# A change to a kernel

A Trainium2 kernel in raw Bass for eight cores. Each change is traced through the code before it is run; then its result is given, and at the end why.

## The inputs

From the reference program:

~~~python
kernel_name = 'mk_seq_postln_d1_jaxref_2048_3afae4'
def setup_inputs(seed: int = 0):
    np.random.seed(seed)
    _w = jnp.asarray
    def _L0_attn_setup():
        import jax, jax.numpy as jnp
        import numpy as np
        DIM = 2048
        N_HEADS = 32
        N_KV_HEADS = 8
        HEAD_DIM = 64
        REPEATS = N_HEADS // N_KV_HEADS
        SLIDING_WINDOW = 1024
        EPS = 1e-06
        B, T = (2, 2048)
        def _alibi_slopes(n):
            r = 2.0 ** (-8.0 / n)
            return jnp.asarray([r ** i for i in range(n)], dtype=jnp.float32)
        def _rms_norm(x, w, eps):
            var = jnp.mean(x * x, axis=-1, keepdims=True)
            return x * jax.lax.rsqrt(var + eps) * w
        key = jax.random.key(seed)
        ks = jax.random.split(key, 6)
        s = 0.02
        return {'x': jax.random.normal(ks[0], (B, T, DIM), jnp.float32), 'wq': jax.random.normal(ks[1], (N_HEADS * HEAD_DIM, DIM), jnp.float32) * s, 'wk': jax.random.normal(ks[2], (N_KV_HEADS * HEAD_DIM, DIM), jnp.float32) * s, 'wv': jax.random.normal(ks[3], (N_KV_HEADS * HEAD_DIM, DIM), jnp.float32) * s, 'wo': jax.random.normal(ks[4], (DIM, N_HEADS * HEAD_DIM), jnp.float32) * s, 'q_norm_w': jnp.ones((N_HEADS * HEAD_DIM,), jnp.float32), 'k_norm_w': jnp.ones((N_KV_HEADS * HEAD_DIM,), jnp.float32)}
    _L0_attn_in = _L0_attn_setup()
    def _L0_ffn_setup():
        import jax, jax.numpy as jnp
        import numpy as np
        NUM_EXPERTS = 8
        TOP_K = 2
        ROUTED_SCALE = 1.0
        D_MODEL = 2048
        D_FFN = 1408
        key = jax.random.key(seed)
        ks = jax.random.split(key, 8)
        s = 0.02
        return {'hidden_states': jax.random.normal(ks[0], (2, 1024, D_MODEL), jnp.float32), 'gate_w': jax.random.normal(ks[1], (NUM_EXPERTS, D_MODEL), jnp.float32) * s, 'w_gate': jax.random.normal(ks[2], (NUM_EXPERTS, D_MODEL, D_FFN), jnp.float32) * s, 'w_up': jax.random.normal(ks[3], (NUM_EXPERTS, D_MODEL, D_FFN), jnp.float32) * s, 'w_down': jax.random.normal(ks[4], (NUM_EXPERTS, D_FFN, D_MODEL), jnp.float32) * s, 'sw_gate': jax.random.normal(ks[5], (D_MODEL, D_FFN), jnp.float32) * s, 'sw_up': jax.random.normal(ks[6], (D_MODEL, D_FFN), jnp.float32) * s, 'sw_down': jax.random.normal(ks[7], (D_FFN, D_MODEL), jnp.float32) * s}
    _L0_ffn_in = _L0_ffn_setup()
    _d = {
        "L0_attn_x": _L0_attn_in["x"],
        "L0_attn_wq": _L0_attn_in["wq"],
        "L0_attn_wk": _L0_attn_in["wk"],
        "L0_attn_wv": _L0_attn_in["wv"],
        "L0_attn_wo": _L0_attn_in["wo"],
        "L0_attn_q_norm_w": _L0_attn_in["q_norm_w"],
        "L0_attn_k_norm_w": _L0_attn_in["k_norm_w"],
        "L0_ffn_gate_w": _L0_ffn_in["gate_w"],
        "L0_ffn_w_gate": _L0_ffn_in["w_gate"],
        "L0_ffn_w_up": _L0_ffn_in["w_up"],
        "L0_ffn_w_down": _L0_ffn_in["w_down"],
        "L0_ffn_sw_gate": _L0_ffn_in["sw_gate"],
        "L0_ffn_sw_up": _L0_ffn_in["sw_up"],
        "L0_ffn_sw_down": _L0_ffn_in["sw_down"],
    }
    _x0 = _d["L0_attn_x"]
    _d["L0_attn_x"] = jax.random.normal(jax.random.fold_in(jax.random.key(seed), 1), (1, 8192, 2048), dtype=_x0.dtype)
    del _x0
    return _d
~~~

## The kernel

This version passes the check below. Parts that the changes do not touch are left out, as marked.

~~~python
import numpy as np
from contextlib import ExitStack
import concourse.bacc as bacc
import concourse.bass as bass
import concourse.mybir as mybir
from concourse.bass import IndirectOffsetOnAxis as IOA
from concourse.bass_utils import run_bass_kernel_spmd
F32 = mybir.dt.float32
BF16 = mybir.dt.bfloat16
I32 = mybir.dt.int32
AF = mybir.ActivationFunctionType
ALU = mybir.AluOpType
AX = mybir.AxisListType
NCORE = 8
TC = 1024
TEXT = 2048
D = 2048
NH = 32
NKV = 8
DH = 64
WIN = 1024
DFF = 1408
NE = 8
NT = TC // 128
NS = TEXT // 128
ND = D // 128
NF = DFF // 128
SLOPES = [float(2.0 ** (-0.25 * h)) for h in range(NH)]
ARENA_BYTES = 211968
NI = NE + 3
CAP = 512
NSLOT = NI * CAP
MAINS = list(range(NE))
SPILLS = list(range(NE, NI))
ORDER = [0, 1, 2, 8, 3, 4, 9, 5, 6, 10, 7]
NPRE0, NPRE1, NPRE2 = 8, 32, 36
PRE_GU = [(e, NF - 1) for e in range(NE)] + [(e, 5) for e in range(2, NE)]
NPRE = 4 * NE + len(PRE_GU)
RT_W = 304
RT_COLS = ((0, 64), (64, 128), (128, 136), (136, 160), (160, 184), (184, 298))
R_MKB, R_DL, R_POS, R_PKI, R_SPI, R_CNT = 21, 22, 37, 53, 73, 83
class Tick:
    def __init__(self, sem):
        self.sem = sem
        self.n = 0
    def up(self):
        self.n += 1
        return self.sem
def build_nc():
    nc = bacc.Bacc("TRN2", target_bir_lowering=False)
    st = ExitStack()
    def din(n, s):
        return nc.dram_tensor(n, s, F32, kind="ExternalInput").ap()
    def dtmp(n, s):
        return nc.dram_tensor(n, s, BF16, kind="Internal").ap()
    XT = din("xt", [NS, 128, D])
    XO = din("xo", [TC, D])
    WKT = din("wkt", [128, ND * 512])
    WVT = din("wvt", [128, ND * 512])
    WQT = din("wqt", [128, ND * D])
    WOT = din("wot", [128, ND * D])
    QNW = din("qnw", [128, D])
    KNW = din("knw", [128, 512])
    GWT = din("gwt", [128, ND * NE])
    WGU = din("wgu", [(NE + 1) * NF * 128, 32 * 128])
    WDN = din("wdn", [(NE + 1) * 4 * 128, NF * 512])
    WGU_H = WGU.rearrange("r (h c) -> (r h) c", h=2)
    WDN_Q = WDN.rearrange("r (h c) -> (r h) c", h=4)
    WGU_B = dtmp("wgu_b", [len(PRE_GU), 128, 32 * 128])
    WDN_B = dtmp("wdn_b", [NE, 4, 128, NF * 512])
    KX = din("kx", [6, TEXT])
    QX = din("qx", [NH, 6, TC])
    QXD = dtmp("qx_b", [NH, 6, TC])
    TCON = din("tcon", [NH, TC])
    SELK = din("selk", [NKV, NH])
    MASKS = din("masks", [128, 256])
    LTRI = din("ltri", [128, 128])
    RTAB = din("rtab", [128, RT_W])
    TOKV = nc.dram_tensor("tokv", [128, 32], I32, kind="ExternalInput").ap()
    TABI = nc.dram_tensor("tabi", [NSLOT, 2], I32, kind="ExternalInput").ap()
    TAB = nc.dram_tensor("slot_table", [NSLOT, 2], I32, kind="Internal").ap()
    Y1D = dtmp("y1d", [TC, D])
    PK = dtmp("pk", [2 * TC, D])
    Y1F = nc.dram_tensor("y1_kept", [TC, D], F32, kind="Internal").ap()
    IDF = din("identf", [128, 128])
    Y = nc.dram_tensor("y", [TC, D], F32, kind="ExternalOutput").ap()
    arena = st.enter_context(
        nc.sbuf_tensor("arena", [128, ARENA_BYTES], mybir.dt.uint8))
    abase = nc.lookup_mloc(arena).addr
    def sb(name, off, shape, dtype):
        return nc.alloc_sbuf_tensor_at(name, shape, dtype, offset=abase + off)
    def sem(name):
        return st.enter_context(nc.semaphore(name))
    RA, RB, RC, RD, RE = 10240, 79872, 113664, 146432, 179200
# ... lines 95 to 105 left out
    spidx = sb("spidx", 145408, [128, 3 * (2 * NF + 16)], I32)
    cnt = sb("cnt", 3008, [128, 5 * NI], I32)
# ... lines 108 to 118 left out
    KTA = sb("KTA", RA, [128, NKV * TEXT], BF16)
    VA = sb("VA", 43008, [128, NS * 4 * 192], BF16)
# ... lines 121 to 131 left out
    QTA = [sb(f"QTA{i}", 100352 + 2048 * i, [128, TC], BF16)
           for i in range(4)]
    F = [sb(f"F{i}", 108544 + 2048 * i, [128, TC], BF16) for i in range(4)]
    X = [sb(f"X{i}", 116736 + 4096 * i, [128, TC], F32) for i in range(2)]
    DEN = [sb(f"DEN{i}", 124928 + 4096 * i, [128, TC], F32)
# ... lines 137 to 139 left out
    WO_EARLY = 8
    woT = [sb(f"woT{i}", RE + 4096 * i if i < 8 else 67584 + 4096 * (i - 8),
              [128, D], BF16) for i in range(ND)]
    ACC = [sb(f"ACC{i}", 43008 + 8192 * i if i < 3 else
# ... lines 144 to 165 left out
    hT = [sb(f"hT{i}", 100352 + 1024 * i, [128, CAP], BF16)
          for i in range(NF)]
    Ygt = [sb(f"Ygt{i}", 90112 + 4096 * i, [128, D], BF16) for i in range(2)]
    gs = [sb(f"gs{i}", 98304 + 1024 * i, [128, 512], BF16) for i in range(2)]
    gu = [sb(f"gu{i}", RD + 8192 * i, [128, 32 * 128], BF16)
          for i in range(4)]
    wd = [sb(f"wd{i}", RE + 11264 * i, [128, NF * 512], BF16)
          for i in range(2)]
    sd = [sb(f"sd{i}", (111616, 122880, 134144, 43008)[i], [128, NF * 512],
             BF16) for i in range(4)]
    Dsb = [sb(f"Dsb{i}", (201728, 205824, 59392, 63488)[i], [128, D], BF16)
           for i in range(4)]
# ... lines 178 to 181 left out
    def psum(name, shape, dtype=F32):
        return pst.enter_context(nc.psum_tensor(name, shape, dtype))
# ... lines 184 to 193 left out
    for i in range(3):
        pst.enter_context(nc.psum_tensor(f"skip{i}", [128, TC], F32))
# ... lines 196 to 201 left out
    pG = [psum(f"pG{i}", [128, 512]) for i in range(2)]
    pU = [psum(f"pU{i}", [128, 512]) for i in range(2)]
    pd = [psum(f"pd{i}", [128, 512]) for i in range(3)]
# ... lines 205 to 259 left out
    s_wcx = [sem(f"weights_cast{i}") for i in range(4)]
# ... lines 261 to 280 left out
    s_rd = sem("route_dve")
    s_gu = [sem(f"gate_up_ld{i}") for i in range(4)]
    s_wd = [sem(f"down_ld{i}") for i in range(2)]
    s_sd = [sem(f"shared_down_ld{i}") for i in range(4)]
    s_yk = [sem(f"y1_back{i}") for i in range(4)]
    s_yp = sem("y1_parked")
    s_gt = [sem(f"gathered{i}") for i in range(2)]
    s_gtp = sem("g_transposed")
    s_gev = sem("g_evac")
    s_eg = sem("gate_proj")
    s_eu = sem("up_proj")
    s_es = sem("silu_set")
    s_eh = sem("h_set")
    s_ed = sem("down_proj")
    s_ee = sem("down_evac")
    s_sa = sem("shared_added")
    s_sc = [sem(f"pk_stored{i}") for i in range(4)]
# ... lines 298 to 306 left out
    NP = NI + 1
    MR = 16 * NI
    def v_of(pos, fc):
        return 2 * fc if pos == 0 else 2 * NF + NF * (pos - 1) + fc
    def v_done(k):
        return 2 * (k + 1) if k < NF else k + 1 + NF
    def m_of(pos, q, a):
        return 16 * (pos - 1) + 4 * q + a
    def m_done(d):
        return 4 * (d + 1)
    def y_of(pos):
        return 2 if pos == 1 else pos % 2
    def spilled(pos):
        return pos > 0 and ORDER[pos - 1] >= NE
    def gu_need(k):
        return sum(32 if spilled(i // NF) else 16
                   for i in range(k % 4, k + 1, 4))
    def wd_need(d):
        return sum(64 if spilled(i // 4 + 1) else 16
                   for i in range(d % 2, d + 1, 2))
    def col(pos):
        return 4 * ORDER[pos - 1]
    def transposes(e, pb, src, half):
        for i in range(7):
            dc = 8 * half + i
            e.transpose(pb[:, 128 * i:128 * (i + 1)],
                        src[:, 128 * dc:128 * (dc + 1)], idb[:])
        dc = 8 * half + 7
        return e.transpose(pb[:, 896:1024], src[:, 128 * dc:128 * (dc + 1)],
                           idb[:])
    def kv_of(s):
        return 2 * (s // 8) + s % 2
# ... lines 339 to 351 left out
    def squares(g):
        if g == 0:
            return [(7, 1)]
        if g == 1:
            return [(0, 0)]
        return [(g - 2, 1), (g - 1, 0)]
    def cast_parts(i):
        if i < 4 * NE:
            r = 128 * i
            return WDN_B[i // 4, i % 4], WDN[r:r + 128, :]
        ex, fc = PRE_GU[i - 4 * NE]
        r = 128 * (NF * ex + fc)
        return WGU_B[i - 4 * NE], WGU[r:r + 128, :]
    def pool_casts(e, first, last):
        for i in range(first, min(last, NPRE)):
            if i >= 4:
                e.wait_ge(s_wcx[i % 4], 16 * (i // 4))
            dst, src = cast_parts(i)
            e.dma_start(dst, src).then_inc(s_wcx[i % 4], 16)
    bound = {}
    def load_gu(e, pos, fc):
        k = NF * pos + fc
        b = k % 4
        if k >= 4:
            e.wait_ge(s_eu, v_done(k - 4))
        inst = ORDER[pos - 1] if pos else NE
        if pos and inst >= NE:
            c = 2 * ((inst - NE) * NF + fc)
            for h in range(2):
                e.indirect_dma_start(
                    gu[b][:, 2048 * h:2048 * (h + 1)], None, WGU_H,
                    IOA(spidx[:, c + h:c + h + 1], 0),
                    bounds_check=bound["gu"], oob_is_err=False
                ).then_inc(s_gu[b], 16)
        elif (inst, fc) in PRE_GU:
            i = PRE_GU.index((inst, fc))
            n = 4 * NE + i
            e.wait_ge(s_wcx[n % 4], 16 * (n // 4 + 1))
            e.dma_start(gu[b][:], WGU_B[i]).then_inc(s_gu[b], 16)
        else:
            r = 128 * (NF * inst + fc)
            e.dma_start(gu[b][:], WGU[r:r + 128, :]).then_inc(s_gu[b], 16)
    def load_down(e, pos, q):
        d = 4 * (pos - 1) + q
        b = d % 2
        if d >= 2:
            e.wait_ge(s_ed, m_done(d - 2))
        inst = ORDER[pos - 1]
        if inst >= NE:
            c = 6 * NF + 4 * ((inst - NE) * 4 + q)
            for h in range(4):
                e.indirect_dma_start(
                    wd[b][:, 1408 * h:1408 * (h + 1)], None, WDN_Q,
                    IOA(spidx[:, c + h:c + h + 1], 0),
                    bounds_check=bound["wd"], oob_is_err=False
                ).then_inc(s_wd[b], 16)
        else:
            n = 4 * inst + q
            e.wait_ge(s_wcx[n % 4], 16 * (n // 4 + 1))
            e.dma_start(wd[b][:], WDN_B[inst, q]).then_inc(s_wd[b], 16)
    def load_shared_down(e, q):
        if q == 3:
            e.wait_ge(s_eu, v_of(2, 0))
        r = 128 * (4 * NE + q)
        e.dma_start(sd[q][:], WDN[r:r + 128, :]).then_inc(s_sd[q], 16)
    def gather(e, pos, a):
        g = 4 * (pos - 1) + a
        if g >= 2:
            e.wait_ge(s_gtp, 2 * (g - 1))
        c = col(pos) + a
        e.indirect_dma_start(
            Ygt[a % 2][:], None, Y1D, IOA(idxall[:, 2 * c:2 * c + 1], 0),
            bounds_check=bound["y1"], oob_is_err=False
        ).then_inc(s_gt[a % 2], 16)
    def scatter(e, pos, a):
        e.wait_ge(s_ee, m_of(pos, 3, a) + 1)
        c = col(pos) + a
        e.indirect_dma_start(
            PK, IOA(idxall[:, 2 * c + 1:2 * c + 2], 0), Dsb[a][:], None,
            bounds_check=bound["pk"], oob_is_err=False
        ).then_inc(s_sc[a], 16)
    def pool_program(e):
        e.dma_start(xr[0][:], XT[0]).then_inc(s_xr[0], 16)
# ... lines 435 to 476 left out
        for fc in range(4):
# ... lines 478 to 490 left out
        for fc in range(4, NF):
# ... lines 492 to 494 left out
        e.wait_ge(s_tkl, 16)
        e.wait_ge(s_rd, R_SPI)
        gather(e, 1, 0)
        gather(e, 1, 1)
        e.wait_ge(s_yp, 16 * NT)
        for pos in range(NP):
            if pos >= 1:
                load_down(e, pos, 0)
                load_down(e, pos, 1)
            if pos + 1 < NP:
                load_gu(e, pos + 1, 0)
            if pos >= 1:
                load_down(e, pos, 2)
            if pos + 1 < NP:
                load_gu(e, pos + 1, 1)
            if pos >= 1:
                load_down(e, pos, 3)
            else:
                gather(e, 1, 2)
                gather(e, 1, 3)
            for fc in range(2, NF if pos + 1 < NP else 0):
                load_gu(e, pos + 1, fc)
                if fc in (2, 3, 7, 9) and pos + 2 < NP:
                    gather(e, pos + 2, (0, 0, 0, 1, 0, 0, 0, 2, 0, 3)[fc])
                if fc == 4 and pos >= 1:
                    for a in range(4):
                        scatter(e, pos, a)
                if fc == 10 and spilled(pos + 1):
                    load_shared_down(e, ORDER[pos] - NE)
                if fc == 6 and pos + 1 == NP - 1:
                    load_shared_down(e, 3)
        for a in range(4):
            scatter(e, NP - 1, a)
    def sync_program(e):
# ... lines 529 to 568 left out
        e.wait_ge(s_eu, v_done(NF * NP - 1))
# ... lines 570 to 573 left out
        for a in range(4):
            e.wait_ge(s_sc[a], 16 * NI)
        for t in range(NT + 1):
            if t < NT:
# ... lines 578 to 599 left out
    def pe_program(e):
# ... lines 601 to 766 left out
        def shared_gate_up(fc):
            b = fc % 4
            e.wait_ge(s_gu[b], 16 * (fc // 4 + 1))
            for th in range(2):
                v = v_of(0, fc) + th
                if v >= 2:
                    e.wait_ge(s_es, v - 1)
                for a in range(ND):
                    i = e.matmul(pG[v % 2][:],
                                 gu[b][:, 128 * a:128 * (a + 1)],
                                 y1v[:, a, 512 * th:512 * (th + 1)],
                                 start=(a == 0), stop=(a == ND - 1))
                i.then_inc(s_eg, 1)
                if v >= 2:
                    e.wait_ge(s_eh, v - 1)
                for a in range(ND):
                    i = e.matmul(pU[v % 2][:],
                                 gu[b][:, 2048 + 128 * a:2176 + 128 * a],
                                 y1v[:, a, 512 * th:512 * (th + 1)],
                                 start=(a == 0), stop=(a == ND - 1))
                i.then_inc(s_eu, 1)
        def gathered_transposed(pos, h):
            a, half = h // 2, h % 2
            if half == 0:
                e.wait_ge(s_gt[a % 2], 16 * (2 * (pos - 1) + a // 2 + 1))
            n = 8 * (pos - 1) + h
            if n >= 1:
                e.wait_ge(s_gev, n)
            transposes(e, ptE, Ygt[a % 2], half).then_inc(s_gtp, 1)
        shared_gate_up(0)
        e.wait_ge(s_lt, 16)
        e.wait_ge(s_rd, R_MKB)
        e.matmul(pL[:, 64:128], LTb[:], mkb[:], start=True, stop=True)
        e.matmul(pL[:, 128:192], ones_b[:], mkb[:], start=True, stop=True
                 ).then_inc(s_rp, 1)
        e.wait_ge(s_yp, 16 * NT)
        for fc in range(1, NF):
# ... lines 804 to 809 left out
        sizes = [e.alloc_register(f"size{i}") for i in range(5)]
        shapes = [e.shape_register(i) for i in range(5)]
        for pos in range(1, NP):
            inst = ORDER[pos - 1]
            e.wait_ge(s_rd, R_CNT)
            for i in range(5):
                e.reg_load(sizes[i], cnt[0:1, 5 * inst + i:5 * inst + i + 1])
            for i in range(5):
                e.move_shape([shapes[i]],
                             [[(one, sizes[i])] + [(one, one)] * 3])
            e.wait_ge(s_gev, 8 * pos)
            yT = ygT[y_of(pos)]
            for fc in range(NF):
                k = NF * pos + fc
                b = k % 4
                v = v_of(pos, fc)
                e.wait_ge(s_gu[b], gu_need(k))
                e.wait_ge(s_es, v - 1)
                for a in range(ND):
                    i = e.matmul(
                        pG[v % 2][:].shape_from_register(shapes[0]),
                        gu[b][:, 128 * a:128 * (a + 1)],
                        yT[:, CAP * a:CAP * (a + 1)]
                        .shape_from_register(shapes[0]),
                        start=(a == 0), stop=(a == ND - 1))
                i.then_inc(s_eg, 1)
                e.wait_ge(s_eh, v - 1)
                for a in range(ND):
                    i = e.matmul(
                        pU[v % 2][:].shape_from_register(shapes[0]),
                        gu[b][:, 2048 + 128 * a:2176 + 128 * a],
                        yT[:, CAP * a:CAP * (a + 1)]
                        .shape_from_register(shapes[0]),
                        start=(a == 0), stop=(a == ND - 1))
                i.then_inc(s_eu, 1)
                if 2 <= fc < 10 and pos + 1 < NP:
                    gathered_transposed(pos + 1, fc - 2)
            e.wait_ge(s_eh, v_of(pos, NF - 1) + 1)
            for q in range(4):
                d = 4 * (pos - 1) + q
                e.wait_ge(s_wd[d % 2], wd_need(d))
                for a in range(4):
                    m = m_of(pos, q, a)
                    if m >= 3:
                        e.wait_ge(s_ee, m - 2)
                    for fc in range(NF):
                        i = e.matmul(
                            pd[m % 3][:].shape_from_register(shapes[1 + a]),
                            hT[fc][:, 128 * a:128 * (a + 1)],
                            wd[d % 2][:, 512 * fc:512 * (fc + 1)]
                            .shape_from_register(shapes[1 + a]),
                            start=(fc == 0), stop=(fc == NF - 1))
                    i.then_inc(s_ed, 1)
        for t in range(NT):
            for q in range(4):
# ... lines 865 to 867 left out
                if m - 3 < MR:
                    e.wait_ge(s_ee, m - 2)
                else:
                    e.wait_ge(s_sa, m - 2 - MR)
# ... lines 872 to 877 left out
    def act_program(e):
# ... lines 879 to 930 left out
        for t in range(NT + 2):
            if t < NT:
# ... lines 933 to 939 left out
                e.activation(ybf[:], ACC[t][:], AF.Identity,
                             bias=small[:, 16 + t:17 + t],
                             scale=small[:, 2 * t + 1:2 * t + 2]
                             ).then_inc(s_ybf, 1)
        e.wait_ge(s_rd, R_DL)
        e.activation(rt["ex"][:], rt["ex"][:], AF.Exp).then_inc(s_gex, 1)
        def silu(v):
            e.wait_ge(s_eg, v + 1)
            if v >= 2:
                e.wait_ge(s_eh, v - 1)
            e.activation(gs[v % 2][:], pG[v % 2][:], AF.Silu
                         ).then_inc(s_es, 1)
        for v in range(2 * NF):
            silu(v)
        for pos in range(1, NP):
            for fc in range(NF):
                silu(v_of(pos, fc))
            for q in range(4):
                for a in range(4):
                    m = m_of(pos, q, a)
                    e.wait_ge(s_ed, m + 1)
                    if q == 0 and pos >= 2:
                        e.wait_ge(s_sc[a], 16 * (pos - 1))
                    e.activation(Dsb[a][:, 512 * q:512 * (q + 1)],
                                 pd[m % 3][:], AF.Copy).then_inc(s_ee, 1)
# ... lines 965 to 976 left out
        def done(i, name=None):
            n[0] += 1
            i.then_inc(s_rd, 1)
            assert name is None or name == n[0], n
        def own():
            e.wait_ge(s_rd, n[0])
        def te(ap):
            return ap.rearrange("p (t e) -> p t e", e=NE)
        def over_t(ap):
            return ap.unsqueeze(1).broadcast_to([128, NT, NE])
        def over_e(ap):
            return ap.unsqueeze(2).broadcast_to([128, NT, NE])
# ... lines 989 to 1029 left out
        done(e.tensor_tensor(r["pos"][:], pL[:, 64:128], r["bs"][:, 0:64],
                             ALU.add), R_POS)
# ... lines 1032 to 1074 left out
        def by_k(ap):
            return ap.rearrange("p (k e) -> p k e", e=NE)
        def over_k(ap):
            return ap.unsqueeze(1).broadcast_to([128, 3, NE])
# ... lines 1079 to 1131 left out
    def dve_program(e):
# ... lines 1133 to 1236 left out
        def queries(jt):
            e.wait_ge(s_ttp, jt + 1)
            for b in range(2):
                i = e.tensor_copy(QTA[(2 * jt + b) % 4][0:64, :],
                                  pTQ[64 * b:64 * (b + 1), :])
            i.then_inc(s_tev, 1)
# ... lines 1243 to 1263 left out
        for t in range(NT + 2):
# ... lines 1265 to 1294 left out
            if 1 <= t <= NT:
# ... lines 1296 to 1304 left out
                e.tensor_scalar(ACC[u][:], ACC[u][:],
                                small[:, 2 * u:2 * u + 1],
                                small[:, 2 * u + 1:2 * u + 2], ALU.subtract,
                                ALU.mult).then_inc(gd.up(), 1)
        route(e)
        def gathered_copied(pos, h):
            a, half = h // 2, h % 2
            e.wait_ge(s_gtp, 8 * (pos - 1) + h + 1)
            e.tensor_copy(
                ygT[y_of(pos)][:].rearrange("p (a s) -> p a s", s=CAP)
                [:, 8 * half:8 * half + 8, 128 * a:128 * (a + 1)],
                ptE[:].rearrange("p (a s) -> p a s", s=128)
            ).then_inc(s_gev, 1)
        e.wait_ge(s_yp, 16 * NT)
        for fc in range(NF):
            for th in range(2):
                v = v_of(0, fc) + th
                e.wait_ge(s_eu, v + 1)
                e.wait_ge(s_es, v + 1)
                e.tensor_tensor(hTs[fc][:, 512 * th:512 * (th + 1)],
                                gs[v % 2][:], pU[v % 2][:], ALU.mult
                                ).then_inc(s_eh, 1)
            if fc in (8, 10):
                for h in range(4):
                    gathered_copied(1, h + (4 if fc == 10 else 0))
        for pos in range(1, NP):
            for fc in range(NF):
                v = v_of(pos, fc)
                e.wait_ge(s_eu, v + 1)
                e.wait_ge(s_es, v + 1)
                e.tensor_tensor(hT[fc][:], gs[v % 2][:], pU[v % 2][:],
                                ALU.mult).then_inc(s_eh, 1)
                if 2 <= fc < 10 and pos + 1 < NP:
                    gathered_copied(pos + 1, fc - 2)
        fd = Tick(s_fd)
        for t in range(NT):
            acc = yk[t % 4]
            e.wait_ge(s_yk[t % 4], 16 * (t // 4 + 1))
            for q in range(4):
                n = 4 * t + q
                e.wait_ge(s_ed, MR + n + 1)
                part = acc[:, 512 * q:512 * (q + 1)]
                e.tensor_tensor(part, part, pd[(MR + n) % 3][:], ALU.add
# ... lines 1348 to 1382 left out
def bf16_round(a):
    u = np.ascontiguousarray(a, dtype=np.float32).view(np.uint32)
    u = (u + 0x7FFF + ((u >> 16) & 1)) & 0xFFFF0000
    return u.astype(np.uint32).view(np.float32)
RT_W = 304
RT_COLS = ((0, 64), (64, 128), (128, 136), (136, 160), (160, 184), (184, 298))
R_MKB, R_DL, R_POS, R_PKI, R_SPI, R_CNT = 21, 22, 37, 53, 73, 83
def head_of(s):
    return 8 * (s // 8) + (s // 2) % 4 + 4 * (s % 2)
def host_consts(core):
    s = np.arange(TEXT)
    kx = np.zeros((6, TEXT), dtype=np.float32)
    kx[0:2] = 128.0 * (s // 128 - 8)
    kx[2:4] = s % 128
    kx[4] = 1.0
    if core == 0:
        kx[5, 0:TC] = -1e5
    slopes = np.array([SLOPES[head_of(i)] for i in range(NH)],
                      dtype=np.float32)
    hi = bf16_round(slopes)
    lo = bf16_round(slopes - hi)
    qx = np.zeros((NH, 6, TC), dtype=np.float32)
    qx[:, 0] = qx[:, 2] = hi[:, None]
    qx[:, 1] = qx[:, 3] = lo[:, None]
    qx[:, 5] = 1.0
    t = np.arange(TC, dtype=np.float32)
    tcon = np.ascontiguousarray(-slopes[:, None] * t[None, :])
    selk = np.zeros((NKV, NH), dtype=np.float32)
    for i in range(NH):
        selk[head_of(i) // 4, i] = -1.0
    ps = np.arange(128)[:, None]
    pt = np.arange(128)[None, :]
    masks = np.zeros((128, 256), dtype=np.float32)
    masks[:, 0:128] = np.where(ps > pt, -1e9, 0.0)
    masks[:, 128:256] = np.where(ps < pt, -1e9, 0.0)
    return dict(kx=kx, qx=qx, tcon=tcon, selk=selk, masks=masks,
                identf=np.eye(128, dtype=np.float32))
def host_moe_consts():
# ... lines 1421 to 1425 left out
    rtab[:, a:b] = np.tile(e8, NT)
    rtab[:, c:d] = np.tile(CAP * e8, NT)
# ... lines 1428 to 1430 left out
    rtab[:, f:g] = np.tile(e8, 3)
    a, b = RT_COLS[5]
    m, n = np.arange(2 * NF), np.arange(16)
    rtab[:, a:a + 6 * NF] = np.tile(256 * (m // 2) + m % 2, 3) + 2 * p
    rtab[:, a + 6 * NF:b] = np.tile(512 * (n // 4) + n % 4, 3) + 4 * p
# ... lines 1436 to 1442 left out
def _get_nc():
    if "nc" not in _nc_cache:
        _nc_cache["nc"] = build_nc()
    return _nc_cache["nc"]
def by_partition(w):
    n = w.shape[1]
    return np.ascontiguousarray(
        w.reshape(ND, 128, n).transpose(1, 0, 2).reshape(128, ND * n))
def gate_up_rows(wg, wu, sg, su):
    out = np.empty((NE + 1, NF, 128, 2, ND, 128), dtype=np.float32)
    for e in range(NE + 1):
        for i, w in enumerate((wg[e], wu[e]) if e < NE else (sg, su)):
            out[e, :, :, i] = (w.reshape(ND, 128, NF, 128)
                               .transpose(2, 1, 0, 3))
    return out.reshape((NE + 1) * NF * 128, 32 * 128)
def down_rows(wd, sd):
    out = np.empty((NE + 1, 4, 128, NF, 512), dtype=np.float32)
    for e in range(NE + 1):
        w = wd[e] if e < NE else sd
        out[e] = w.reshape(NF, 128, 4, 512).transpose(2, 1, 0, 3)
    return out.reshape((NE + 1) * 4 * 128, NF * 512)
# ... lines 1464 to 1502 left out
~~~

## The check

Each version is built for the chip and then run in the instruction-level simulator with its race detector on. The run must end, and the outputs must be finite and agree with the reference within bounds. A version can fail by a data race, a semaphore race, a deadlock, NaN or inf, wrong values, a read of memory that it has not written, or a refusal by the build. The simulator fills memory that was never written with NaN and refuses most reads of bytes that still belong to an earlier tile.

## Change 1, to the kernel above

~~~diff
--- before.py
+++ after.py
@@ -30,9 +30,9 @@
 NI = NE + 3
 CAP = 512
 NSLOT = NI * CAP
-MAINS = list(range(NE))
-SPILLS = list(range(NE, NI))
-ORDER = [0, 1, 2, 8, 3, 4, 9, 5, 6, 10, 7]
+BESIDE = {2: 9, 4: 10, 6: 11}
+GATHERS = [1, 2, 9, 3, 4, 10, 5, 6, 11, 7, 8]
+DOWNS = [1, 2, 9, 3, 4, 10, 5, 6, 11, 7, 8]
 NPRE0, NPRE1, NPRE2 = 8, 32, 36
 PRE_GU = [(e, NF - 1) for e in range(NE)] + [(e, 5) for e in range(2, NE)]
 NPRE = 4 * NE + len(PRE_GU)
@@ -165,6 +165,10 @@
            for i in range(NF)]
     hT = [sb(f"hT{i}", 100352 + 1024 * i, [128, CAP], BF16)
           for i in range(NF)]
+    hTo = [sb(f"hTo{i}", 111616 + 1024 * i, [128, CAP], BF16)
+           for i in range(NF)]
+    wdo = sb("wdo", 122880, [128, NF * 512], BF16)
+    guo = sb("guo", 134144, [128, 32 * 128], BF16)
     Ygt = [sb(f"Ygt{i}", 90112 + 4096 * i, [128, D], BF16) for i in range(2)]
     gs = [sb(f"gs{i}", 98304 + 1024 * i, [128, 512], BF16) for i in range(2)]
     gu = [sb(f"gu{i}", RD + 8192 * i, [128, 32 * 128], BF16)
@@ -281,6 +285,9 @@
     s_rd = sem("route_dve")
     s_gu = [sem(f"gate_up_ld{i}") for i in range(4)]
     s_wd = [sem(f"down_ld{i}") for i in range(2)]
+    s_oz = sem("over_zeroed")
+    s_guo = sem("gate_up_over_ld")
+    s_wdo = sem("down_over_ld")
     s_sd = [sem(f"shared_down_ld{i}") for i in range(4)]
     s_yk = [sem(f"y1_back{i}") for i in range(4)]
     s_yp = sem("y1_parked")
@@ -304,28 +311,30 @@
     VAv = VA[:].rearrange("p (j k c) -> p j k c", k=4, c=192)
     qnv = qn[:].rearrange("p (j t c) -> p j t c", t=NT, c=128)
     y1v = y1T[:].rearrange("p (a t) -> p a t", t=TC)
-    NP = NI + 1
     MR = 16 * NI
-    def v_of(pos, fc):
-        return 2 * fc if pos == 0 else 2 * NF + NF * (pos - 1) + fc
-    def v_done(k):
-        return 2 * (k + 1) if k < NF else k + 1 + NF
-    def m_of(pos, q, a):
-        return 16 * (pos - 1) + 4 * q + a
-    def m_done(d):
-        return 4 * (d + 1)
+    v_at, m_at = {}, {}
+    for fc in range(NF):
+        v_at[0, fc] = 2 * fc + 1
+    nv, nm = 2 * NF, 0
+    for pos in range(1, NE + 1):
+        for fc in range(NF):
+            v_at[pos, fc] = nv
+            nv += 1
+            if pos in BESIDE:
+                v_at[BESIDE[pos], fc] = nv
+                nv += 1
+            if pos - 1 in BESIDE and 4 <= fc < 8:
+                for a in range(4):
+                    m_at[BESIDE[pos - 1], fc - 4, a] = nm
+                    nm += 1
+        for q in range(4):
+            for a in range(4):
+                m_at[pos, q, a] = nm
+                nm += 1
     def y_of(pos):
-        return 2 if pos == 1 else pos % 2
-    def spilled(pos):
-        return pos > 0 and ORDER[pos - 1] >= NE
-    def gu_need(k):
-        return sum(32 if spilled(i // NF) else 16
-                   for i in range(k % 4, k + 1, 4))
-    def wd_need(d):
-        return sum(64 if spilled(i // 4 + 1) else 16
-                   for i in range(d % 2, d + 1, 2))
+        return 2 if pos == 1 or pos > NE else pos % 2
     def col(pos):
-        return 4 * ORDER[pos - 1]
+        return 4 * (pos - 1)
     def transposes(e, pb, src, half):
         for i in range(7):
             dc = 8 * half + i
@@ -373,17 +382,9 @@
         k = NF * pos + fc
         b = k % 4
         if k >= 4:
-            e.wait_ge(s_eu, v_done(k - 4))
-        inst = ORDER[pos - 1] if pos else NE
-        if pos and inst >= NE:
-            c = 2 * ((inst - NE) * NF + fc)
-            for h in range(2):
-                e.indirect_dma_start(
-                    gu[b][:, 2048 * h:2048 * (h + 1)], None, WGU_H,
-                    IOA(spidx[:, c + h:c + h + 1], 0),
-                    bounds_check=bound["gu"], oob_is_err=False
-                ).then_inc(s_gu[b], 16)
-        elif (inst, fc) in PRE_GU:
+            e.wait_ge(s_eu, v_at[(k - 4) // NF, (k - 4) % NF] + 1)
+        inst = pos - 1 if pos else NE
+        if (inst, fc) in PRE_GU:
             i = PRE_GU.index((inst, fc))
             n = 4 * NE + i
             e.wait_ge(s_wcx[n % 4], 16 * (n // 4 + 1))
@@ -391,31 +392,47 @@
         else:
             r = 128 * (NF * inst + fc)
             e.dma_start(gu[b][:], WGU[r:r + 128, :]).then_inc(s_gu[b], 16)
+    def load_gu_over(e, pos, fc):
+        if fc:
+            e.wait_ge(s_eu, v_at[pos, fc - 1] + 1)
+        elif pos > NE + 1:
+            e.wait_ge(s_eu, v_at[pos - 1, NF - 1] + 1)
+        c = 2 * ((pos - NE - 1) * NF + fc)
+        for h in range(2):
+            e.indirect_dma_start(
+                guo[:, 2048 * h:2048 * (h + 1)], None, WGU_H,
+                IOA(spidx[:, c + h:c + h + 1], 0),
+                bounds_check=bound["gu"], oob_is_err=False
+            ).then_inc(s_guo, 16)
     def load_down(e, pos, q):
         d = 4 * (pos - 1) + q
         b = d % 2
         if d >= 2:
-            e.wait_ge(s_ed, m_done(d - 2))
-        inst = ORDER[pos - 1]
-        if inst >= NE:
-            c = 6 * NF + 4 * ((inst - NE) * 4 + q)
-            for h in range(4):
-                e.indirect_dma_start(
-                    wd[b][:, 1408 * h:1408 * (h + 1)], None, WDN_Q,
-                    IOA(spidx[:, c + h:c + h + 1], 0),
-                    bounds_check=bound["wd"], oob_is_err=False
-                ).then_inc(s_wd[b], 16)
+            e.wait_ge(s_ed, m_at[(d - 2) // 4 + 1, (d - 2) % 4, 3] + 1)
+        n = 4 * (pos - 1) + q
+        e.wait_ge(s_wcx[n % 4], 16 * (n // 4 + 1))
+        e.dma_start(wd[b][:], WDN_B[pos - 1, q]).then_inc(s_wd[b], 16)
+    def load_down_over(e, pos, q):
+        if q:
+            e.wait_ge(s_ed, m_at[pos, q - 1, 3] + 1)
+        elif pos > NE + 1:
+            e.wait_ge(s_ed, m_at[pos - 1, 3, 3] + 1)
+        c = 6 * NF + 4 * ((pos - NE - 1) * 4 + q)
+        for h in range(4):
+            e.indirect_dma_start(
+                wdo[:, 1408 * h:1408 * (h + 1)], None, WDN_Q,
+                IOA(spidx[:, c + h:c + h + 1], 0),
+                bounds_check=bound["wd"], oob_is_err=False
+            ).then_inc(s_wdo, 16)
+    def load_shared_down(e, q):
+        if q < 2:
+            e.wait_ge(s_ed, m_at[NI, 3, 3] + 1)
         else:
-            n = 4 * inst + q
-            e.wait_ge(s_wcx[n % 4], 16 * (n // 4 + 1))
-            e.dma_start(wd[b][:], WDN_B[inst, q]).then_inc(s_wd[b], 16)
-    def load_shared_down(e, q):
-        if q == 3:
-            e.wait_ge(s_eu, v_of(2, 0))
+            e.wait_ge(s_eu, v_at[NI, NF - 1] + 1)
         r = 128 * (4 * NE + q)
         e.dma_start(sd[q][:], WDN[r:r + 128, :]).then_inc(s_sd[q], 16)
     def gather(e, pos, a):
-        g = 4 * (pos - 1) + a
+        g = 4 * GATHERS.index(pos) + a
         if g >= 2:
             e.wait_ge(s_gtp, 2 * (g - 1))
         c = col(pos) + a
@@ -424,7 +441,7 @@
             bounds_check=bound["y1"], oob_is_err=False
         ).then_inc(s_gt[a % 2], 16)
     def scatter(e, pos, a):
-        e.wait_ge(s_ee, m_of(pos, 3, a) + 1)
+        e.wait_ge(s_ee, m_at[pos, 3, a] + 1)
         c = col(pos) + a
         e.indirect_dma_start(
             PK, IOA(idxall[:, 2 * c + 1:2 * c + 2], 0), Dsb[a][:], None,
@@ -497,34 +514,64 @@
         gather(e, 1, 0)
         gather(e, 1, 1)
         e.wait_ge(s_yp, 16 * NT)
-        for pos in range(NP):
-            if pos >= 1:
-                load_down(e, pos, 0)
-                load_down(e, pos, 1)
-            if pos + 1 < NP:
+        e.wait_ge(s_oz, 2)
+        load_gu(e, 1, 0)
+        load_gu(e, 1, 1)
+        gather(e, 1, 2)
+        gather(e, 1, 3)
+        load_gu(e, 1, 2)
+        load_gu(e, 1, 3)
+        for pos in range(1, NE + 1):
+            over = BESIDE.get(pos)
+            late = BESIDE.get(pos - 1)
+            if over:
+                load_gu_over(e, over, 0)
+            for fc in range(4, NF):
+                load_gu(e, pos, fc)
+                if over and fc >= 5:
+                    load_gu_over(e, over, fc - 4)
+                if pos < NE:
+                    if fc in (4, 5, 7, 9):
+                        a = (0, 0, 0, 0, 0, 1, 0, 2, 0, 3)[fc]
+                        gather(e, pos + 1, a)
+                if fc == 4 and pos >= 2:
+                    for a in range(4):
+                        scatter(e, pos - 1, a)
+                if late and fc >= 6 and fc < 10:
+                    load_down_over(e, late, fc - 6)
+                if pos == 7 and fc == 7:
+                    load_shared_down(e, 2)
+                if pos == 7 and fc == 9:
+                    load_shared_down(e, 3)
+                if pos == 8 and fc in (6, 8):
+                    load_shared_down(e, fc // 2 - 3)
+            if over:
+                for fc in range(7, NF):
+                    load_gu_over(e, over, fc)
+            load_down(e, pos, 0)
+            load_down(e, pos, 1)
+            if pos < NE:
                 load_gu(e, pos + 1, 0)
-            if pos >= 1:
-                load_down(e, pos, 2)
-            if pos + 1 < NP:
+            nxt = BESIDE.get(pos + 1)
+            if nxt:
+                gather(e, nxt, 0)
+                gather(e, nxt, 1)
+            load_down(e, pos, 2)
+            if nxt:
+                gather(e, nxt, 2)
+            if pos < NE:
                 load_gu(e, pos + 1, 1)
-            if pos >= 1:
-                load_down(e, pos, 3)
-            else:
-                gather(e, 1, 2)
-                gather(e, 1, 3)
-            for fc in range(2, NF if pos + 1 < NP else 0):
-                load_gu(e, pos + 1, fc)
-                if fc in (2, 3, 7, 9) and pos + 2 < NP:
-                    gather(e, pos + 2, (0, 0, 0, 1, 0, 0, 0, 2, 0, 3)[fc])
-                if fc == 4 and pos >= 1:
-                    for a in range(4):
-                        scatter(e, pos, a)
-                if fc == 10 and spilled(pos + 1):
-                    load_shared_down(e, ORDER[pos] - NE)
-                if fc == 6 and pos + 1 == NP - 1:
-                    load_shared_down(e, 3)
+            load_down(e, pos, 3)
+            if nxt:
+                gather(e, nxt, 3)
+            if late:
+                for a in range(4):
+                    scatter(e, late, a)
+            if pos < NE:
+                load_gu(e, pos + 1, 2)
+                load_gu(e, pos + 1, 3)
         for a in range(4):
-            scatter(e, NP - 1, a)
+            scatter(e, NE, a)
     def sync_program(e):
         e.dma_start(kwb[:], KNW).then_inc(s_kwl, 16)
         e.dma_start(idf[:], IDF).then_inc(s_idf, 16)
@@ -566,7 +613,7 @@
         e.dma_start(idxall[:].rearrange("p (a c) -> p a c", c=2),
                     TAB.rearrange("(a p) c -> p a c", p=128)
                     ).then_inc(s_tkl, 16)
-        e.wait_ge(s_eu, v_done(NF * NP - 1))
+        e.wait_ge(s_eu, v_at[NE, NF - 1] + 1)
         e.wait_ge(s_yp, 16 * NT)
         for t in range(4):
             e.dma_start(yk[t][:], Y1F[128 * t:128 * (t + 1), :]
@@ -768,7 +815,7 @@
             b = fc % 4
             e.wait_ge(s_gu[b], 16 * (fc // 4 + 1))
             for th in range(2):
-                v = v_of(0, fc) + th
+                v = 2 * fc + th
                 if v >= 2:
                     e.wait_ge(s_es, v - 1)
                 for a in range(ND):
@@ -787,9 +834,10 @@
                 i.then_inc(s_eu, 1)
         def gathered_transposed(pos, h):
             a, half = h // 2, h % 2
+            g = GATHERS.index(pos)
             if half == 0:
-                e.wait_ge(s_gt[a % 2], 16 * (2 * (pos - 1) + a // 2 + 1))
-            n = 8 * (pos - 1) + h
+                e.wait_ge(s_gt[a % 2], 16 * (2 * g + a // 2 + 1))
+            n = 8 * g + h
             if n >= 1:
                 e.wait_ge(s_gev, n)
             transposes(e, ptE, Ygt[a % 2], half).then_inc(s_gtp, 1)
@@ -808,58 +856,80 @@
         one = e.alloc_register("one")
         e.reg_mov(one, 1)
         sizes = [e.alloc_register(f"size{i}") for i in range(5)]
-        shapes = [e.shape_register(i) for i in range(5)]
-        for pos in range(1, NP):
-            inst = ORDER[pos - 1]
-            e.wait_ge(s_rd, R_CNT)
+        shapes = [[e.shape_register(5 * j + i) for i in range(5)]
+                  for j in range(2)]
+        def instance_sizes(pos):
             for i in range(5):
-                e.reg_load(sizes[i], cnt[0:1, 5 * inst + i:5 * inst + i + 1])
+                c = 5 * (pos - 1) + i
+                e.reg_load(sizes[i], cnt[0:1, c:c + 1])
             for i in range(5):
-                e.move_shape([shapes[i]],
+                e.move_shape([shapes[pos > NE][i]],
                              [[(one, sizes[i])] + [(one, one)] * 3])
-            e.wait_ge(s_gev, 8 * pos)
+        def gate_up(pos, fc, w):
+            v = v_at[pos, fc]
+            cols = shapes[pos > NE][0]
             yT = ygT[y_of(pos)]
+            e.wait_ge(s_es, v - 1)
+            for a in range(ND):
+                i = e.matmul(
+                    pG[v % 2][:].shape_from_register(cols),
+                    w[:, 128 * a:128 * (a + 1)],
+                    yT[:, CAP * a:CAP * (a + 1)].shape_from_register(cols),
+                    start=(a == 0), stop=(a == ND - 1))
+            i.then_inc(s_eg, 1)
+            e.wait_ge(s_eh, v - 1)
+            for a in range(ND):
+                i = e.matmul(
+                    pU[v % 2][:].shape_from_register(cols),
+                    w[:, 2048 + 128 * a:2176 + 128 * a],
+                    yT[:, CAP * a:CAP * (a + 1)].shape_from_register(cols),
+                    start=(a == 0), stop=(a == ND - 1))
+            i.then_inc(s_eu, 1)
+        def down(pos, q, h, w):
+            for a in range(4):
+                m = m_at[pos, q, a]
+                cols = shapes[pos > NE][1 + a]
+                if m >= 3:
+                    e.wait_ge(s_ee, m - 2)
+                for fc in range(NF):
+                    i = e.matmul(
+                        pd[m % 3][:].shape_from_register(cols),
+                        h[fc][:, 128 * a:128 * (a + 1)],
+                        w[:, 512 * fc:512 * (fc + 1)]
+                        .shape_from_register(cols),
+                        start=(fc == 0), stop=(fc == NF - 1))
+                i.then_inc(s_ed, 1)
+        e.wait_ge(s_rd, R_CNT)
+        for pos in range(1, NE + 1):
+            over = BESIDE.get(pos)
+            late = BESIDE.get(pos - 1)
+            instance_sizes(pos)
+            e.wait_ge(s_gev, 8 * (GATHERS.index(pos) + 1))
+            if over:
+                instance_sizes(over)
+                e.wait_ge(s_gev, 8 * (GATHERS.index(over) + 1))
             for fc in range(NF):
                 k = NF * pos + fc
-                b = k % 4
-                v = v_of(pos, fc)
-                e.wait_ge(s_gu[b], gu_need(k))
-                e.wait_ge(s_es, v - 1)
-                for a in range(ND):
-                    i = e.matmul(
-                        pG[v % 2][:].shape_from_register(shapes[0]),
-                        gu[b][:, 128 * a:128 * (a + 1)],
-                        yT[:, CAP * a:CAP * (a + 1)]
-                        .shape_from_register(shapes[0]),
-                        start=(a == 0), stop=(a == ND - 1))
-                i.then_inc(s_eg, 1)
-                e.wait_ge(s_eh, v - 1)
-                for a in range(ND):
-                    i = e.matmul(
-                        pU[v % 2][:].shape_from_register(shapes[0]),
-                        gu[b][:, 2048 + 128 * a:2176 + 128 * a],
-                        yT[:, CAP * a:CAP * (a + 1)]
-                        .shape_from_register(shapes[0]),
-                        start=(a == 0), stop=(a == ND - 1))
-                i.then_inc(s_eu, 1)
-                if 2 <= fc < 10 and pos + 1 < NP:
+                e.wait_ge(s_gu[k % 4], 16 * (k // 4 + 1))
+                gate_up(pos, fc, gu[k % 4])
+                if over:
+                    e.wait_ge(s_guo, 32 * (NF * (over - NE - 1) + fc + 1))
+                    gate_up(over, fc, guo)
+                if late and 4 <= fc < 8:
+                    q = fc - 4
+                    e.wait_ge(s_eh, v_at[late, NF - 1] + 1)
+                    e.wait_ge(s_wdo, 64 * (4 * (late - NE - 1) + q + 1))
+                    down(late, q, hTo, wdo)
+                if 2 <= fc < 10 and pos < NE:
                     gathered_transposed(pos + 1, fc - 2)
-            e.wait_ge(s_eh, v_of(pos, NF - 1) + 1)
+            e.wait_ge(s_eh, v_at[pos, NF - 1] + 1)
             for q in range(4):
                 d = 4 * (pos - 1) + q
-                e.wait_ge(s_wd[d % 2], wd_need(d))
-                for a in range(4):
-                    m = m_of(pos, q, a)
-                    if m >= 3:
-                        e.wait_ge(s_ee, m - 2)
-                    for fc in range(NF):
-                        i = e.matmul(
-                            pd[m % 3][:].shape_from_register(shapes[1 + a]),
-                            hT[fc][:, 128 * a:128 * (a + 1)],
-                            wd[d % 2][:, 512 * fc:512 * (fc + 1)]
-                            .shape_from_register(shapes[1 + a]),
-                            start=(fc == 0), stop=(fc == NF - 1))
-                    i.then_inc(s_ed, 1)
+                e.wait_ge(s_wd[d % 2], 16 * (d // 2 + 1))
+                down(pos, q, hT, wd[d % 2])
+                if pos + 1 in BESIDE:
+                    gathered_transposed(BESIDE[pos + 1], 2 * q)
+                    gathered_transposed(BESIDE[pos + 1], 2 * q + 1)
         for t in range(NT):
             for q in range(4):
                 if t == 0:
@@ -951,17 +1021,24 @@
                          ).then_inc(s_es, 1)
         for v in range(2 * NF):
             silu(v)
-        for pos in range(1, NP):
+        def down_copied(pos, q):
+            n = DOWNS.index(pos)
+            for a in range(4):
+                m = m_at[pos, q, a]
+                e.wait_ge(s_ed, m + 1)
+                if q == 0 and n >= 1:
+                    e.wait_ge(s_sc[a], 16 * n)
+                e.activation(Dsb[a][:, 512 * q:512 * (q + 1)], pd[m % 3][:],
+                             AF.Copy).then_inc(s_ee, 1)
+        for pos in range(1, NE + 1):
             for fc in range(NF):
-                silu(v_of(pos, fc))
+                silu(v_at[pos, fc])
+                if pos in BESIDE:
+                    silu(v_at[BESIDE[pos], fc])
+                if pos - 1 in BESIDE and 4 <= fc < 8:
+                    down_copied(BESIDE[pos - 1], fc - 4)
             for q in range(4):
-                for a in range(4):
-                    m = m_of(pos, q, a)
-                    e.wait_ge(s_ed, m + 1)
-                    if q == 0 and pos >= 2:
-                        e.wait_ge(s_sc[a], 16 * (pos - 1))
-                    e.activation(Dsb[a][:, 512 * q:512 * (q + 1)],
-                                 pd[m % 3][:], AF.Copy).then_inc(s_ee, 1)
+                down_copied(pos, q)
         for t in range(NT):
             p = t % 2
             e.wait_ge(s_fd, 9 * t + 7)
@@ -1309,16 +1386,18 @@
         route(e)
         def gathered_copied(pos, h):
             a, half = h // 2, h % 2
-            e.wait_ge(s_gtp, 8 * (pos - 1) + h + 1)
+            e.wait_ge(s_gtp, 8 * GATHERS.index(pos) + h + 1)
             e.tensor_copy(
                 ygT[y_of(pos)][:].rearrange("p (a s) -> p a s", s=CAP)
                 [:, 8 * half:8 * half + 8, 128 * a:128 * (a + 1)],
                 ptE[:].rearrange("p (a s) -> p a s", s=128)
             ).then_inc(s_gev, 1)
         e.wait_ge(s_yp, 16 * NT)
+        e.memset(guo[:], 0.0).then_inc(s_oz, 1)
+        e.memset(wdo[:], 0.0).then_inc(s_oz, 1)
         for fc in range(NF):
             for th in range(2):
-                v = v_of(0, fc) + th
+                v = 2 * fc + th
                 e.wait_ge(s_eu, v + 1)
                 e.wait_ge(s_es, v + 1)
                 e.tensor_tensor(hTs[fc][:, 512 * th:512 * (th + 1)],
@@ -1327,15 +1406,21 @@
             if fc in (8, 10):
                 for h in range(4):
                     gathered_copied(1, h + (4 if fc == 10 else 0))
-        for pos in range(1, NP):
+        def gated(pos, fc, h):
+            v = v_at[pos, fc]
+            e.wait_ge(s_eu, v + 1)
+            e.wait_ge(s_es, v + 1)
+            e.tensor_tensor(h[fc][:], gs[v % 2][:], pU[v % 2][:], ALU.mult
+                            ).then_inc(s_eh, 1)
+        for pos in range(1, NE + 1):
             for fc in range(NF):
-                v = v_of(pos, fc)
-                e.wait_ge(s_eu, v + 1)
-                e.wait_ge(s_es, v + 1)
-                e.tensor_tensor(hT[fc][:], gs[v % 2][:], pU[v % 2][:],
-                                ALU.mult).then_inc(s_eh, 1)
-                if 2 <= fc < 10 and pos + 1 < NP:
+                gated(pos, fc, hT)
+                if pos in BESIDE:
+                    gated(BESIDE[pos], fc, hTo)
+                if 2 <= fc < 10 and pos < NE:
                     gathered_copied(pos + 1, fc - 2)
+            for h in range(8 if pos + 1 in BESIDE else 0):
+                gathered_copied(BESIDE[pos + 1], h)
         fd = Tick(s_fd)
         for t in range(NT):
             acc = yk[t % 4]
@@ -1384,9 +1469,6 @@
     u = np.ascontiguousarray(a, dtype=np.float32).view(np.uint32)
     u = (u + 0x7FFF + ((u >> 16) & 1)) & 0xFFFF0000
     return u.astype(np.uint32).view(np.float32)
-RT_W = 304
-RT_COLS = ((0, 64), (64, 128), (128, 136), (136, 160), (160, 184), (184, 298))
-R_MKB, R_DL, R_POS, R_PKI, R_SPI, R_CNT = 21, 22, 37, 53, 73, 83
 def head_of(s):
     return 8 * (s // 8) + (s // 2) % 4 + 4 * (s % 2)
 def host_consts(core):
~~~

### Trace

1. The hunks, in order.
- Constants: `ORDER` is replaced by `BESIDE`, `GATHERS`, `DOWNS`; overflow instances become pos 9, 10, 11 and run beside pos 2, 4, 6.
- Buffers: `hTo` at 111616–122880, `wdo` 122880–134144, `guo` 134144–142336, over the ranges of `sd[0]`, `sd[1]`, `sd[2]`.
- Semaphores: `s_oz`, `s_guo`, `s_wdo` are new.
- Numbering: tables `v_at`, `m_at` replace the functions; `y_of` sends pos 9–11 to `ygT[2]`.
- Loads: `load_gu_over`, `load_down_over` are new; `load_shared_down` gets new waits.
- The Pool loop is reordered, with `scatter(e, late, a)` near the end of a trip.
- Sync: the `yk` wait changes to `v_at[NE, NF - 1] + 1`.
- PE: ten shape registers, `gate_up`, `down`, and late downs at fc 4–7.
- ACT: `down_copied`, with a wait counted by `DOWNS`.
- DVE: two memsets, `gated`, and new places for `gathered_copied`.
- The duplicated host constants are removed.

2. Numbering. Shared products take v = 0..21, and `v_at[0, fc] = 2*fc + 1` names the second half, so `+ 1` gives 2*(fc+1), the old `v_done`. Pos 1 takes 22..32; pos 2 and 9 alternate from 33, so (2,0)=33 and (9,0)=34. For downs: pos 1 has m 0–15, pos 2 has 16–31, pos 9 has 32–47 (assigned inside pos 3's fc loop at fc 4–7), and pos 3 has 48–63. PE, ACT and DVE issue in that order.

3. Are the new buffers free and written? `sd[2]` starts at `guo`, and `q >= 2` waits for `v_at[NI, NF - 1] + 1`, the last read of `guo`. `sd[0]` and `sd[1]` cover `hTo` and `wdo`, and wait for `m_at[NI, 3, 3] + 1`, their last read. Both waits close. Rows skipped by the bounds check read zeros, because Pool waits `s_oz` 2 before the first overflow load, and DVE increments it from both memsets. `hTo` is written in full by `gated`. What routing data lies in 122880–142336 at the memset is in left-out lines, so the matter stays undecided.

4. `ygT[2]` is reused by pos 9. `gathered_copied(9, h)` runs on DVE after `gated(1, 10, hT)`, which waited `s_eu` for pos 1's last gate-up. Pos 10 is copied after pos 3's products, which follow pos 9's. No overlap there.

5. Pool against PE, pos 1. `load_gu(1,4)` waits 23, then `gather(2,0)` (g=4) waits `s_gtp` 6, already met. `gather(2,3)` (g=7) waits 12, PE's h=3 at fc 5, which needs only gathers 0 and 1. In the tail, `gather(9,0)` waits 14 and `gather(9,1)` 16, reached at fc 7 and fc 9. `load_down(1,2)` waits `s_ed` 4. ACT's `down_copied(1, 0)` has n=0 and waits for no scatter, so PE reaches 4. `gather(9,2)` waits 18, which PE gives after its q=0. The trip completes.

6. Pos 2. `load_gu_over(9,0)` has no wait. At Pool fc=5, `load_gu(2,5)` waits for (2,1), then `load_gu_over(9,1)` for (9,0); PE runs (2,0),(9,0),(2,1) before it needs the second overflow load. At fc=7, `gather(3,2)` (g=14) waits 26, PE's h=1 after (9,3), whose load was issued just before. `scatter(1, a)` is issued at fc 4, so ACT's n=1 wait on `s_sc[a]` 16 at m=16 is met before Pool blocks in `load_down(2,2)`. This trip completes too.

7. Pos 3, with late=9. At fc 4 Pool issues `scatter(2, a)`, bringing each `s_sc[a]` to 32. ACT's `down_copied(9, 0)` has n=2 and waits 32. Overflow downs are loaded at Pool fc 6–9, and `load_down_over(9,1)` waits for (9,0,3)+1 = 36, which PE reaches at its fc 4. After fc 7 PE has done m 32–47, and `s_ee` can reach 48.

8. Does the tail of pos 3 still move? Pool's order there is `load_down(3,0)`, `load_down(3,1)`, `load_gu(4,0)`, `gather(10,0)`, `gather(10,1)`, `load_down(3,2)`, `gather(10,2)`, `load_gu(4,1)`, `load_down(3,3)`, `gather(10,3)`, and only then
`if late: for a in range(4): scatter(e, late, a)`.
ACT evacuates m=48 in `down_copied(3, 0)`. `DOWNS.index(3)` is 3, so `e.wait_ge(s_sc[a], 16 * n)` needs `s_sc[0]` = 48: the scatters of pos 1, 2 and 9. `scatter(9, 0)` has not been issued.

9. Does Pool get past `load_down(3,2)` anyway? d = 10, so it waits `m_at[3, 0, 3] + 1` = 52 on `s_ed`. PE can finish m = 48, 49, 50 into the three `pd` tensors. For m=51 `down` runs `e.wait_ge(s_ee, m - 2)`, which is 49. `s_ee` stops at 48, because ACT is held at m=48. So `s_ed` stops at 51, Pool stays at 52, `scatter(9, 0)` is never issued, and `s_sc[0]` stays 32. ACT waits on Pool, Pool on PE, PE on ACT.

10. Could something else break the cycle? The only code printed that raises `s_sc` is `scatter`, and its calls are all in the printed part of the Pool program. The architecture page of the Trainium skill gives each engine its own instruction stream and program counter, synchronised only by semaphores. Pool's stream therefore does not pass its blocked wait to reach the later scatter. With four `pd` tensors m=51 would have had a free one, but `pd` has three. The cycle does not depend on timing or routing counts: an instance with zero tokens still issues every wait.

11. Remaining places, briefly. The `yk` load waits for the last gate-up in the new order, pos 8. `s_gu` and `s_wd` now count 16 per main load, matching `16 * (k // 4 + 1)` and `16 * (d // 2 + 1)`. The Trainium skill does not say how many shape registers exist. Pos 5 and pos 7 have the same tail order as pos 3, but pos 3 is met first.

12. Weighing: the cycle in pos 3 is certain on every schedule, while the memset's neighbours are open only because lines are unseen, and the register count because the Trainium skill does not say how many shape registers exist. The forecast is that the run stops in pos 3, with `s_ed` at 51, `s_ee` at 48 and `s_sc[0]` at 32: a deadlock.

Verdict before the run: it deadlocks (chance of passing: 3 in 100).

### Result

The version deadlocked.

~~~text
DeadlockException: Deadlock detected!
simulate(): machine quiescent with 36 timeline(s) still parked — deadlock:
  core 0 I-15267: parked on SemWait { wait: SyncWait { sync_type: semaphore, id: 239, ant_name: Some("pk_stored0"), wait_mode: sem_ge_imm, wait_value: Some(48), wait_reg: None }, receive_overhead_ns: 8 }
  core 0 I-17224: parked on SemWait { wait: SyncWait { sync_type: semaphore, id: 230, ant_name: Some("g_transposed"), wait_mode: sem_ge_imm, wait_value: Some(41), wait_reg: None }, receive_overhead_ns: 7 }
  core 0 I-18184: parked on SemWait { wait: SyncWait { sync_type: semaphore, id: 236, ant_name: Some("down_proj"), wait_mode: sem_ge_imm, wait_value: Some(52), wait_reg: None }, receive_overhead_ns: 8 }
[cut]
~~~

## Trying a fix

Steps 8 and 9 found it. ACT is parked on `pk_stored0` at 48, Pool on `down_proj` at 52, and DVE on `g_transposed` at 41 behind them; the rest is cut. `scatter(e, late, a)` must precede `load_down(e, pos, 2)`, which mends pos 5 and 7 too.

~~~diff
--- before.py
+++ after.py
@@ -551,4 +551,7 @@
             load_down(e, pos, 0)
             load_down(e, pos, 1)
+            if late:
+                for a in range(4):
+                    scatter(e, late, a)
             if pos < NE:
                 load_gu(e, pos + 1, 0)
@@ -565,7 +568,4 @@
             if nxt:
                 gather(e, nxt, 3)
-            if late:
-                for a in range(4):
-                    scatter(e, late, a)
             if pos < NE:
                 load_gu(e, pos + 1, 2)
~~~

In pos 3 `scatter(9, a)` waits only for `s_ee` up to 48, which PE's late downs at fc 4 to 7 supply from loads already issued. `s_sc[a]` then reaches 48 before Pool waits for 52. Scatter order still matches `DOWNS`, and eleven scatters still give `16 * NI`. The risk is a later fault never reached, such as the shared-down loads or left-out final lines; their printed waits look sound, so passing is likely. Chance of passing: 85 in 100.

The patched version passed the check.

The run confirms that the deadlock is gone and shows no later fault in the simulator; the patched version was not run on a chip. The patch cures the fault, but Pool now waits for the late evacuations before `load_gu(e, pos + 1, 0)` and the next gathers; just before `load_down(e, pos, 2)` would also serve. "`s_sc[a]` then reaches 48 before Pool waits for 52" is false: Pool only issues the scatters first. "PE's late downs" do not supply `s_ee`; ACT's copies raise it.

## Why change 1 failed

A count that an engine waits for must come from work issued before its issuing queue blocks on progress that this very wait holds back. The rule comes from the code's waits; separate instruction streams joined by semaphores, from the Trainium skill's architecture page. Before the change Pool issued an instance's scatters at `fc == 4` of the next instance's loads, ahead of the down loads that hang on ACT's copies. A chip would hang too (not run).

The trace in hindsight. The forecast was right, and steps 8 and 9 decided it. Step 11 is false in "Pos 5 and pos 7 have the same tail order as pos 3": for pos 7, `BESIDE.get(8)` is None, so no gather stands in its tail; only pos 5 has the same sequence. The late scatters still followed `load_down(e, pos, 2)` in all three. Step 3 is false as a general statement in "Rows skipped by the bounds check read zeros": the memsets run once and pos 9, 10 and 11 share `guo` and `wdo`, so a row skipped after an earlier overflow load has filled it still holds that load's weights. This has no part in the deadlock. Step 6 overstates in "is met before Pool blocks in `load_down(2,2)`": Pool only issues `scatter(1, a)` before that wait, which is enough for the trip to complete. The doubt about the number of shape registers is settled for the build, since the version reached simulation. What lies under the memsets rested on left-out lines; the deadlock does not settle it, but the patched version, which keeps them, passed the simulator.

To carry over. When in-order queues are rearranged around a counted wait, check that each store the count includes is issued before that queue's next wait on work that the engine standing at the counted wait holds back, using the number of output buffers as the slack.
